# A change to a kernel

A Trainium2 kernel in raw Bass. Each change is traced through the code before it is run; then its result is given, and at the end why.

## The inputs

From the reference program:

~~~python
kernel_name = 'mk_metaformer_d2_conv_nhwc768_r4_6e9143'
~~~

The reference program's inputs, by name, type and shape:

~~~text
x: float32 [8, 16, 16, 192]
L0_conv_w_qkv: float32 [576, 192]
L0_conv_b_qkv: float32 [576]
L0_conv_w_proj: float32 [192, 192]
L0_conv_b_proj: float32 [192]
L0_ffn_Wg: float32 [32, 192]
L0_ffn_e_bias: float32 [32]
L0_ffn_W_gate_up: float32 [32, 192, 928]
L0_ffn_W_down: float32 [32, 464, 192]
L0_ffn_Wsg: float32 [192, 928]
L0_ffn_Wsu: float32 [192, 928]
L0_ffn_Wsd: float32 [928, 192]
L1_conv_Wq: float32 [192, 192]
L1_conv_bq: float32 [192]
L1_conv_Wk: float32 [192, 192]
L1_conv_bk: float32 [192]
L1_conv_Wv: float32 [192, 192]
L1_conv_bv: float32 [192]
L1_conv_Wo: float32 [192, 192]
L1_conv_bo: float32 [192]
L1_ffn_norm1_w: float32 [192]
L1_ffn_w_qkv: float32 [192, 288]
L1_ffn_w_out: float32 [192, 192]
L1_ffn_norm2_w: float32 [192]
L1_ffn_w_router: float32 [192, 16]
L1_ffn_w_gate_up: float32 [16, 192, 768]
L1_ffn_w_down: float32 [16, 384, 192]
~~~

## The kernel

This version passes the check below. Parts that the changes do not touch are left out, as marked.

~~~python
from contextlib import ExitStack
import numpy as np
import concourse.bass as bass
from concourse import mybir
P = 128
B, IMG, C = 8, 16, 192
NT = B * IMG * IMG // P
TOK = NT * P
NH, HD = 12, 16
WIN = 7
KC, KP, KH = 2, C // 2, C - P
E0, I0, IS0, TOP0, CAP = 32, 464, 928, 6, 48
SLOT = 64
NPAIR = E0 // 2
# ... lines 15 to 17 left out
E1, FF, NKV = 16, 384, 3
REP = NH // NKV
DC1 = FF // P
NSORT = 2 * TOK // P + E1
KW0 = 11 * IMG
BIG = 3.0e38
NEG = -1.0e30
RING = 5
REG = TOK // P
NBLOCK = E1 * REG + 1
WRING = 6
TURN = 12
WSLOTS = TURN
TILES = (2 * TOK + E1 * (P - 1)) // P
LAST = TILES - (NSORT // TURN - 1) * TURN
EARLY = 12
TOKC, FIRST, ROW1 = C + KH, C + KH + 1, C + KH + 2
# ... lines 35 to 41 left out
I32 = mybir.dt.int32
# ... lines 43 to 46 left out
CF = {}
CB = {}
def _lay(table, items):
    at = 0
    for name, n in items:
        table[name] = (at, n)
# ... lines 53 to 59 stand in the diff
    f = np.zeros((P, NCF), np.float32)
    b = np.zeros((P, NCB), np.float32)
    p = np.arange(P)
    def put(arr, table, name, val):
        at, n = table[name]
        arr[:, at:at + n] = np.asarray(val, np.float32).reshape(P, n) if np.ndim(val) > 1 else val
    put(f, CF, "ident", np.eye(P))
    put(f, CF, "iota_slot", np.arange(CAP))
    put(f, CF, "iota_tok", np.arange(P))
    s = np.arange(2)[None, :, None] * P + p[:, None, None]
    inv = (1.0 / np.float32(10000.0) ** (np.arange(0, HD, 2, dtype=np.float32) / HD)).astype(np.float32)
    ang = (s.astype(np.float32) * inv[None, None, :]).astype(np.float32)
    put(f, CF, "cos", np.concatenate([np.cos(ang), np.cos(ang)], 2).reshape(P, -1))
    put(f, CF, "sin", np.concatenate([np.sin(ang), np.sin(ang)], 2).reshape(P, -1))
    put(f, CF, "tiles", np.arange(16) * P)
    put(f, CF, "sorted", np.arange(NSORT))
    put(f, CF, "half", np.stack([p < SLOT, p >= SLOT], 1))
    put(f, CF, "neg", np.repeat([-0.5, 1e-6, 1e-5], 2))
    put(f, CF, "back", -P)
# ... lines 79 to 85 stand in the diff
    put(b, CB, "identb", np.eye(P))
    put(b, CB, "tri", (p[:, None] < p[None, :]))
    put(b, CB, "ones", 1.0)
    start = np.clip(np.arange(IMG) - WIN // 2, 0, IMG - WIN)
    axis, token = np.arange(IMG)[None, None, :], np.arange(2)[None, :] * P + p[:, None]
    lies, sees_n, sees_w = (np.zeros((P, 2, 2, IMG)) for _ in range(3))
    for n, at in enumerate((token // IMG, token % IMG)):
        lies[:, :, n] = axis == at[:, :, None]
        first = start[at][:, :, None]
        sees_n[:, :, n] = np.where((axis >= first) & (axis < first + WIN), 0.0, NEG)
    sees_w[:, :, 0] = np.where(lies[:, :, 0] > 0, 0.0, NEG)
    put(b, CB, "lies", lies.reshape(P, -1))
    put(b, CB, "sees_n", sees_n.reshape(P, -1))
    put(b, CB, "sees_w", sees_w.reshape(P, -1))
    c0 = np.where(p[:, None] >= p[None], 0.0, NEG)
    put(b, CB, "mask_c0", np.tile(c0, (1, 4)))
    k2 = np.arange(2 * P)
    put(b, CB, "mask_c1", np.tile(np.where(P + p[:, None] >= k2[None], 0.0, NEG), (1, 2)))
    put(b, CB, "tokinfo", np.stack([np.zeros(P), p, np.ones(P), np.ones(P), p, np.ones(P)], 1))
# ... lines 105 to 148 left out
def build(nc, d, out):
    ctx = ExitStack()
    with ctx:
        def sb(name, shape, dt=F32):
            return ctx.enter_context(nc.sbuf_tensor(name, shape, dt))
# ... lines 154 to 157 left out
        def cst(name):
            at, n = CF[name]
            return cf[:, at:at + n]
# ... lines 161 to 163 left out
        ident = cst("ident")
        x_all = sb("x_all", [P, NT, C])
        m_rows2 = sb("m_rows2", [P, 2, 2, ROW1])
        mask12_all = sb("mask12_all", [P, NT, 2, E1], BF16)
        before_all = sb("before_all", [P, NT + 1, E1], BF16)
        w12_all = sb("w12_all", [P, NT, 2])
# ... lines 170 to 178 left out
        R = sb("R", [P, RALL])
# ... lines 180 to 189 left out
        ring = [carve(GUW0 + DNW0, False) for _ in range(2)]
# ... lines 191 to 193 left out
        def half(k):
# ... lines 195 to 257 left out
        ids_f = sb("ids_f", [P, NPAIR])
        ids_i = sb("ids_i", [P, NPAIR], I32)
# ... lines 260 to 267 left out
        xs_words = sb("xs_words", [P, WRING * ROW1])
        xs = xs_words[:, 0:2 * C].rearrange("p (r c) -> p r c", r=2)
        xf = xs_words[:, :].rearrange("p (r c) -> p r c", r=WRING)
        qk_window = R[:, 0:4 * NH * HD].rearrange("p (r e) -> p r e", e=HD)
        at = 4 * NH * HD
        u_all = R[:, at:at + NT * C].rearrange("p (n c) -> p n c", n=NT)
        at += NT * C
# ... lines 275 to 286 left out
        y_back = R[:, at:at + 2 * NT * C].rearrange("p (k n c) -> p k n c", k=2, n=NT)
        at += WSLOTS * W1
        assert at <= RALL - 4 * FF
        rope_c = xs_words[:, 0:15 * HD].rearrange("p (h e) -> p h e", e=HD)
        rope_s = sb("rope_s", [P, 15, HD])[:, :, :]
        v_causal = sb("v_causal", [P, 2, NKV, HV])
# ... lines 293 to 299 stand in the diff
        cmp3 = sb("cmp3", [P, NSORT, E1])
        slot_g = sb("slot_g", [P, 2, E1])
        slot_m = sb("slot_m", [P, 3, 2, E1])
        slots = sb("slots", [P, 3, 2])
        slots2 = sb("slots2", [P, 2, 2, 2], I32)
        tile_e = sb("tile_e", [P, NSORT])
        tile_ei = sb("tile_ei", [P, NSORT], I32)
# ... lines 307 to 313 stand in the diff
        early = sb("early", [P, E1 + 2])
        ahead_by = sb("ahead_by", [P, E1])
        h1 = R[:, RALL - 4 * FF:RALL].rearrange("p (r f) -> p r f", r=4)
        BK = [ctx.enter_context(nc.psum_tensor(f"bank{j}", [P, 512], F32)) for j in range(8)]
        S0, S1, T0, T1, O0, O1, M0, M1 = BK
        PT, OB = [T0, T1], [O0, O1]
        LOGITS, RANKS = M1[:, 2 * C:2 * C + 2 * E1], M1[:, 2 * C + 2 * E1:2 * C + 4 * E1]
        TOTAL = M1[:, 2 * C + 4 * E1:2 * C + 5 * E1]
        def score_bank(a, u):
            return ((S0, M0, S1) if a is CAUSAL else (S0, S1, M0))[u % 3]
        POS, IDS = 2 * C, 2 * C + 2 * E0
        GU = [(S0, S1), (O0, O1)]
        GATE = [(T0, T1), (O0, O1), (S0, S1)]
# ... lines 327 to 333 stand in the diff
            if name not in S:
                S[name] = sem(name)
            return S[name]
# ... lines 337 to 352 left out
            eng.wait_ge(psem(name, a), count(a, name, i, k))
        for n in ("cf_loaded", "cb_loaded", "x0_loaded", "x1_loaded", "x_loaded", "wqkv_loaded", "wproj_loaded", "router_loaded",
                  "shared_loaded", "wsd_loaded", "wc_loaded",
# ... lines 356 to 366 stand in the diff
            s(f"b_rows{j}")
        for j in range(WSLOTS):
            s(f"weights{j}")
# ... lines 370 to 372 left out
        for j in range(WRING):
# ... lines 374 to 403 left out
        def piece_cols(pieces, width):
            order = sorted(range(len(pieces)), key=lambda c: -pieces[c][1])
# ... lines 406 to 419 left out
        def split_qk(a, i, link):
# ... lines 421 to 425 left out
            def part(side, at, n=1):
                r0, rows = ((q0, nq), (k0, nk), (row0, nq + nk))[side]
                return qk_parts[:, r0:r0 + rows, at:at + n, :]
            def one(side, at, n=1):
                return part(side, at, n).rearrange("p r s e -> p r (s e)")
            def first():
# ... lines 432 to 438 left out
            def last():
                link.inc(nc.vector.tensor_tensor(one(0, 4), fq, one(0, 1), ALU.subtract))
                link(nc.vector.tensor_tensor(one(1, 5), fk, one(1, 1), ALU.subtract))
# ... lines 442 to 444 left out
            def places_k():
                nc.vector.tensor_copy(one(1, 2), one(1, 1))
                nc.vector.tensor_copy(part(1, 3, 2), part(1, 0).to_broadcast([P, nk, 2, HD])).then_inc(psem("parts"), 1)
            return [first,
                    lambda: link(nc.vector.tensor_tensor(f, f, one(2, 0), ALU.subtract)),
                    lambda: link(nc.vector.tensor_copy(one(2, 1), f)),
                    last, places_q, places_k]
        def sight(side, a):
            for t in range(2):
                r0 = qk_rows(a, t)[side]
                name = "lies" if side else "sees_n" if a is NEIGH else "sees_w"
                nc.vector.tensor_copy(qk_parts[:, r0:r0 + NH, 6:8, :].rearrange("p r s e -> p r (s e)"),
                                      cstb(name, t * 2 * HD, 2 * HD).unsqueeze(1).to_broadcast([P, NH, 2 * HD]))
# ... lines 458 to 576 left out
        def attention_dve(dve, a, i, link, between={}):
# ... lines 578 to 607 left out
        def attention_act(act, a, i, before={}, last=lambda: None, turned=lambda: None):
# ... lines 609 to 651 left out
        def transpose_rows(rows, first, second):
            nc.tensor.transpose(M0[:, first:first + P], rows[:, 0:P], ident)
            for k in range(2):
                ins = nc.tensor.matmul(M0[half(k), second:second + P], rows[:, P:C], ident, start=True, stop=True)
            return ins
        def rows_of(k, t):
            return slice(0, P) if k == 0 else half(t)
        def transpose_pair(pe, src, bank=M0):
# ... lines 660 to 664 left out
        def copy_pair(dst, bank=M0):
            return nc.scalar.activation(dst[:, :, :], bank[0:KP, :].rearrange("p (k t) -> p k t", k=KC), ACT.Copy)
        def qk_banks(a, i):
            return enumerate((S0, S1) if a is NEIGH or i == 0 else (M0, M1) if i == 1 else (O1, O1))
        def v_bank(a, i, t):
            return OB[t][:, 0:C] if a is NEIGH or i == 0 else (M1 if i == 1 else O1)[:, t * C:(t + 1) * C]
        def conv_qk_pe(pe, a, src, w, i, tiles=(0, 1)):
            for t, bank in qk_banks(a, i):
                if t not in tiles:
# ... lines 674 to 689 left out
        def conv_qk_dve(dve, a, brow, i, tiles=(0, 1)):
            dst = qk_window if a is WINDOW else qk
            for t, bank in qk_banks(a, i):
                if t not in tiles:
# ... lines 694 to 708 left out
        def turns(eng, n, body, first=0):
            with eng.Fori(first, n - 1) as i:
                body(i, True)
            body(n - 1, False)
        def tile_x(i, t):
            return x_all[:, bass.ds(2 * i + t, 1), :].rearrange("p a c -> p (a c)")
        def image_x(i):
            return x_all[:, bass.ds(2 * i, 2), :]
        def two(psum_cols):
            return psum_cols.rearrange("p (t c) -> p t c", t=2)
        def add_bias(link, i):
            link(nc.vector.tensor_tensor(image_x(i), image_x(i),
                                         brow[:, 3 * C:4 * C].unsqueeze(1).to_broadcast([P, 2, C]), ALU.add))
        def ln_stats(link, i, ready, mv=mean_var):
# ... lines 723 to 729 left out
        def ln_apply(dst, i, mv=mean_var, rs=rstd):
            for t in range(2):
                ins = nc.vector.tensor_scalar(dst[:, t, 0:C], tile_x(i, t), mv[:, t, 0:1], rs[:, t:t + 1],
                                              ALU.subtract, ALU.mult)
            return ins
        sx = sorted_x[0:NBLOCK * P, :].rearrange("(n p) c -> n p c", p=P)
        sz = sorted_x[0:E1 * REG * P, :].rearrange("(i n p) c -> i p n c", i=B, p=P)
        ty = [token_y[k * TOK:(k + 1) * TOK, :].rearrange("(n p) c -> p n c", p=P) for k in range(2)]
# ... lines 738 to 741 left out
        def _(sp):
# ... lines 743 to 754 left out
            sp.dma_start(x_all[:, 4:NT, :], x_d[:, 4:NT, :]).then_inc(s("x_loaded"), 16)
# ... lines 756 to 758 left out
                sp.dma_start(ring_dn[j % RING], d["ffn0_dn"][j]).then_inc(s(f"weights{RING + j % RING}"), 16)
            for j in range(2):
                load_gate_up(j)
                load_down(j)
# ... lines 763 to 776 stand in the diff
                load_gate_up(j)
                load_down(j)
            for j0 in range(RING, NPAIR, 2):
# ... lines 780 to 783 left out
                for j in range(j0, last):
                    sp.wait_ge(s("b_y"), (j - RING) // 2 + 1)
# ... lines 786 to 788 left out
            def load_weights(t, j, ready=lambda: None):
                expert = sp.value_load(tile_ei[0:1, bass.ds(t, 1)], min_val=0, max_val=E1 - 1)
                ready()
                sp.dma_start(w1_ring[j], d["ffn1_w"][bass.ds(expert, 1)].rearrange("a p w -> (a p) w"))\
                    .then_inc(s(f"weights{j}"), 16)
            def load_rows(t, j, ready=lambda: None):
                block = sp.value_load(tile_bi[0:1, bass.ds(t, 1)], min_val=0, max_val=NBLOCK - 1)
                ready()
                sp.dma_start(xf[:, j, :], sx[bass.ds(block, 1)].rearrange("a p c -> (a p) c"))\
                    .then_inc(s(f"f_loaded{j}"), 16)
            sp.wait_ge(s("e_tiles"), 1)
            load_weights(0, 0)
            sp.wait_ge(s("scattered0"), 64 * (B // 2))
            sp.wait_ge(s("scattered1"), 64 * (B // 2 - 1))
            for t in (0, 1):
                load_rows(t, t)
            for t in (1, 2):
                load_weights(t, t)
            for t in (2, 3):
                load_rows(t, t)
            load_weights(3, 3)
            for t in (4, 5):
                load_rows(t, t)
# ... lines 812 to 818 stand in the diff
                rows_ahead(t, t)
            sp.wait_ge(s("e_tiles"), 2)
            sp.wait_ge(s("scattered1"), 64 * (B // 2))
            def f_body(n, more, first=False):
                for j in range(0, TURN, 2):
                    for r in range(2):
                        if (more or j + r + 4 + WRING < LAST) and (j or not first):
                            rows_ahead(n * TURN + j + r + 4, (j + r + 4) % WRING)
                    for r in range(2):
                        t = n * TURN + j + r
                        if more:
# ... lines 830 to 837 stand in the diff
                for k in range(2):
                    sp.dma_start(y_back[:, k, n0:n1, :], ty[k][:, n0:n1, :]).then_inc(s(f"back{b}"), 16)
            o = out.rearrange("(n p) c -> p n c", p=P)
            for n in range(NT):
                sp.wait_ge(s("g_out"), n + 1)
                sp.dma_start(o[:, n, :], x_all[:, n, :]).then_inc(s("stored"), 16)
            sp.wait_ge(s("stored"), 16 * NT)
        @block.gpsimd
        def _(pool):
            def root(link, src, eps, dst=rstd):
                link(nc.gpsimd.tensor_tensor(dst[:, :], src, cst("neg")[:, eps:eps + 2], ALU.add))
                return nc.gpsimd.tensor_tensor(dst[:, :], dst[:, :], cst("neg")[:, 0:2], ALU.pow)
# ... lines 850 to 855 left out
            def a_body(i, more):
                link = Links(pool, s("a_pool"), i, 2)
                link.base = link.base + 1
                if more:
                    a_root(link, 2 * i + 2, EPS6)
                    a_root(link, 2 * i + 3, EPS5)
# ... lines 862 to 868 stand in the diff
                                        in_offset=bass.IndirectOffsetOnAxis(ids_i[:, j:j + 1], 0))\
                    .then_inc(s(f"b_rows{j // 2}"), 16)
            pool.wait_ge(s("a_done"), B + 1)
# ... lines 872 to 882 left out
            def c_onehot(i, t):
                for j in range(NPAIR):
                    ins = nc.gpsimd.tensor_scalar(comb_s[i % 2][:, t, j, :], cst("iota_tok"), ids_rel[:, j:j + 1], None,
# ... lines 886 to 888 left out
                link(nc.gpsimd.tensor_tensor(ids_rel[:, :], ids_rel[:, :], cst("back").to_broadcast([P, NPAIR]),
                                             ALU.add))
            def c_scatter(m):
                pool.wait_ge(s("c_slots"), m + 1)
                for k in range(2):
                    for t in range(2):
                        pool.indirect_dma_start(out=sorted_x[:, :],
                                                out_offset=bass.IndirectOffsetOnAxis(slots_i(m)[:, k, t:t + 1], 0),
# ... lines 897 to 899 left out
            pool.wait_ge(s("b_y"), 6)
# ... lines 901 to 904 left out
            pool.wait_ge(s("zeroed"), 16 * (B + 1))
            for i in range(-1, B):
# ... lines 907 to 919 left out
                if i >= 2:
                    c_scatter(i - 2)
                if 0 <= i < B - 3:
# ... lines 923 to 942 stand in the diff
                act.wait_ge(s("a_xT"), k)
                copy_pair(headT, S0).then_inc(s("a_xTc"), 1)
            a_head(0, 1)
            run(qk_copies_act(act, NEIGH, 0))
            def a_body(i, more):
                attention_act(act, NEIGH, i, last=lambda: a_head(i + 1, i + 2))
                act.wait_ge(s("a_tT"), i + 1)
                nc.scalar.activation(xnT_all[:, :, :], M0[:, :].rearrange("p (k t) -> p k t", k=KC), ACT.Copy)\
                    .then_inc(s("a_tTc"), 1)
                act.wait_ge(s("a_logits"), i + 1)
                nc.scalar.activation(expl[:, :, :], two(M1[:, 0:2 * E0]), ACT.Exp, scale=-1.0).then_inc(s("a_expl"), 1)
# ... lines 954 to 959 left out
                nc.scalar.activation(scratch[:, 12:13], cst("neg")[:, 0:1], ACT.Exp)
# ... lines 961 to 963 left out
            def b_rows(jj):
                act.wait_ge(s("b_xT"), jj + 1)
                nc.scalar.activation(xsT[:, :, :, :], M0[:, :].rearrange("p (r k t) -> p r k t", r=2, k=KC),
                                     ACT.Copy).then_inc(s("b_xTc"), 1)
# ... lines 968 to 978 left out
            def w_head(m):
                act.wait_ge(s("w_xT"), m + 1)
                copy_pair(headT, O1 if m > 1 else (S0, M1)[m]).then_inc(s("w_xTc"), 1)
            def c_head(m):
                act.wait_ge(s("c_xT"), m + 1)
                copy_pair(xcT, M0 if m else O0).then_inc(s("c_xTc"), 1)
            def m_head(m):
                act.wait_ge(s("m_xT"), m + 1)
                copy_pair(mT, M1).then_inc(s("m_xTc"), 1)
# ... lines 988 to 1048 left out
            def f_rows(t, j):
                act.wait_ge(s("f_xT"), t + 1)
                nc.scalar.activation(xsT[:, j % 2, :, :], PT[j % 2][:, 0:2 * P].rearrange("p (k t) -> p k t", k=KC),
                                     ACT.Copy).then_inc(s("f_xTc"), 1)
            def f_silu(t, j):
                act.wait_ge(s("f_gu"), t + 1)
                nc.scalar.activation(h1[:, j % 4, :], GU[j % 2][0][:, 0:FF], ACT.Silu).then_inc(s("f_silu"), 1)
# ... lines 1056 to 1058 left out
            for t in range(2):
                f_silu(t, t)
# ... lines 1061 to 1064 left out
            def f_body(n, more):
                for j in range(0, TURN, 2):
                    t = n * TURN + j
                    for r in (2, 3):
                        if more or j + r < LAST:
                            f_silu(t + r, j + r)
                    for r in (4, 5):
                        if more or j + r < LAST:
                            f_rows(t + r, j + r)
            turns(act, NSORT // TURN, f_body)
        @block.vector
        def _(dve):
# ... lines 1077 to 1089 left out
            ahead = [("a_done", 1), ("row_stored", 16), ("b_yc", 1), ("f_yc", 2)]
# ... lines 1091 to 1097 left out
            dve.wait_ge(s("x0_loaded"), 16)
            run(a_norm(link, 0, 1))
            dve.wait_ge(s("cb_loaded"), 16)
            nc.vector.tensor_copy(cb[:, :], y0_words[:, 0:NCB])
# ... lines 1102 to 1109 stand in the diff
            conv_v_dve(dve, NEIGH, brow, 0)
            for side in range(2):
# ... lines 1112 to 1118 stand in the diff
            dve.wait_ge(s("x1_loaded"), 16)
            def a_tail(link, i):
                dve.wait_ge(s("a_shared"), i + 1)
                link(nc.vector.tensor_tensor(image_x(i), image_x(i), two(M1[:, 0:2 * C]), ALU.add))
                dve.wait_ge(s("a_ids"), i + 1)
                link(nc.vector.tensor_tensor(ids_acc[:, :, :], ids_acc[:, :, :],
                                             M1[:, IDS:IDS + 3 * NPAIR].rearrange("p (j n) -> p j n", n=3), ALU.add))
                link(nc.vector.tensor_scalar(tokinfo[:, :, 0], tokinfo[:, :, 0], 2.0, None, ALU.add))
                nc.vector.memset(scratch[:, 15:16], 0.0).then_inc(s("a_done"), 1)
            def a_body(i, more, first=False):
                link = Links(dve, s("a_link"), i, LINKS["A"])
                link.base = link.base + (A_FIRST if first else A_FIRST - A_TAIL)
# ... lines 1131 to 1137 left out
                if not first:
                    a_tail(link, i - 1)
                await_(dve, NEIGH, "proj", i, 1)
                link(nc.vector.tensor_tensor(image_x(i), image_x(i), two(T0[:, 0:2 * C]), ALU.add))
# ... lines 1142 to 1150 left out
                if first:
# ... lines 1152 to 1155 left out
                link(nc.vector.tensor_tensor(choice[:, :, 0, 0:E0], sig[:, :, :],
                                             ebias[:, :].unsqueeze(1).to_broadcast([P, 2, E0]), ALU.add))
# ... lines 1158 to 1176 left out
                for g in range(GP):
# ... lines 1178 to 1180 left out
                    if g == 1:
                        dve.wait_ge(s("a_pos"), i + 1)
                        link(nc.vector.tensor_tensor(pos[:, :, :], two(M1[:, POS:POS + 2 * E0]), sig[:, :, :], ALU.add))
                    if g in (1, 2):
                        t = g - 1
                        nc.vector.tensor_tensor(onehot[t][:, :, 0:CAP],
                                                cst("iota_slot").unsqueeze(1).to_broadcast([P, E0, CAP]),
                                                pos[:, t, :].unsqueeze(2).to_broadcast([P, E0, CAP]), ALU.is_equal)\
# ... lines 1189 to 1193 left out
                if more and not first:
                    link.end()
            a_body(0, True, True)
            turns(dve, B, a_body, first=1)
            dve.wait_ge(s("a_ids"), B)
            nc.vector.tensor_tensor(ids_acc[:, :, :], ids_acc[:, :, :],
                                    M1[:, IDS:IDS + 3 * NPAIR].rearrange("p (j n) -> p j n", n=3), ALU.add)\
                .then_inc(s("b_link"), 1)
            dve.wait_ge(s("b_link"), 1)
            nc.vector.scalar_tensor_tensor(ids_f[:, :], ids_acc[:, :, 0], float(P), ids_acc[:, :, 1], ALU.mult, ALU.add)\
# ... lines 1204 to 1210 stand in the diff
            def slot_weights(j0, j1, n):
                for step, ins in enumerate((
                        lambda: nc.vector.tensor_tensor(wslot[:, j0:j1, :], pair_w(j0, j1),
                                                        cst("half").unsqueeze(1).to_broadcast([P, j1 - j0, 2]), ALU.mult),
                        lambda: nc.vector.tensor_tensor(wsl[:, j0:j1], wslot[:, j0:j1, 0], wslot[:, j0:j1, 1], ALU.add),
                        lambda: nc.vector.tensor_tensor(wsl[:, j0:j1], wsl[:, j0:j1], ids_acc[:, j0:j1, 2], ALU.mult))):
                    ins().then_inc(s("b_weights"), 1)
                    dve.wait_ge(s("b_weights"), 3 * n + step + 1)
            def b_body(jj, more):
                link = Links(dve, s("b_done"), jj, LINKS["B"])
                for r in range(2):
                    dve.wait_ge(s(f"b_silu{r}"), jj + 1)
                    dve.wait_ge(s(f"b_gu{r}"), 2 * jj + 2)
                    nc.vector.tensor_tensor(h_sb[:, r, :], h_sb[:, r, :], (S1, O1)[r][:, 0:I0], ALU.mult)\
                        .then_inc(s(f"b_h{r}"), 1)
# ... lines 1226 to 1240 stand in the diff
                if jj in first_of:
                    j0, j1 = first_of[jj]
                    for n in range(j0 // 2, j1 // 2):
                        dve.wait_ge(s(f"b_rows{n}"), 32)
# ... lines 1245 to 1249 left out
            def combine(m):
                dve.wait_ge(s("c_comb"), 2 * m + 2)
                link(nc.vector.tensor_tensor(image_x(m), image_x(m), two((T1 if m == 1 else M1)[:, 0:2 * C]), ALU.add))
# ... lines 1253 to 1270 left out
            def causal_sums(m):
                await_(dve, CAUSAL, "proj", m, 1)
                link(nc.vector.tensor_tensor(image_u(m), image_u(m), two(M0[:, 0:2 * C]), ALU.add))
                u_ready()
                link(nc.vector.tensor_tensor(image_x(m), image_x(m), image_u(m), ALU.add))
            def m_rows(m):
                if m >= 2:
                    dve.wait_ge(s(f"scattered{m % 2}"), 64 * (m // 2))
                nc.vector.tensor_scalar(m_row(m)[:, :, TOKC], m_row(m)[:, :, TOKC], 4.0 * P, None, ALU.add)
                rms(1, "h", m, m_row(m), "c_mr")
            def rotate(m, t):
# ... lines 1282 to 1285 left out
                for wait, dst, tab in ((link.inc, rope_c, "cos"), (link, rope_s, "sin")):
                    wait(nc.vector.tensor_tensor(dst, raw, cst(tab)[:, t * HD:(t + 1) * HD].unsqueeze(1)
                                                 .to_broadcast([P, 15, HD]), ALU.mult))
                h = HD // 2
                for r0, h0, n in ((q0, 0, NH), (k0, NH, nk)):
                    c, sn = rope_c[:, h0:h0 + n, :], rope_s[:, h0:h0 + n, :]
                    link.inc(nc.vector.tensor_tensor(qk[:, r0:r0 + n, 0:h], c[:, :, 0:h], sn[:, :, h:HD],
                                                     ALU.subtract))
                    (link if h0 else link.inc)(nc.vector.tensor_tensor(qk[:, r0:r0 + n, h:HD], sn[:, :, 0:h],
# ... lines 1295 to 1297 left out
            def highest_logit(i):
                dve.wait_ge(s("c_logits"), i + 1)
                nc.vector.tensor_reduce(wsum[:, :, 0], two(LOGITS), AX, ALU.max, negate=True)\
# ... lines 1301 to 1337 left out
            def ranked(i):
                dve.wait_ge(s("c_rank"), i + 1)
                nc.vector.tensor_tensor(slot_g[:, :, :], two(RANKS),
                                        cst("regions").unsqueeze(1).to_broadcast([P, 2, E1]), ALU.add)\
                    .then_inc(s("c_ranked"), 1)
            def sorted_rows(i):
# ... lines 1344 to 1348 left out
                link(nc.vector.tensor_tensor(slot_m[:, 2, :, :], chosen(1),
                                             cst("experts").unsqueeze(1).to_broadcast([P, 2, E1]), ALU.mult))
# ... lines 1351 to 1412 left out
            def c_causal(i):
                def window_sums():
                    await_(dve, WINDOW, "proj", i + 1, 1)
                    link(nc.vector.tensor_tensor(image_x(i + 1), image_x(i + 1),
                                                 two(projected(WINDOW, i + 1)[:, 0:2 * C]), ALU.add))
# ... lines 1418 to 1453 left out
            def elink(ins, wait=True):
                done[0] += 1
                ins.then_inc(s("e_link"), 1)
                if wait:
                    dve.wait_ge(s("e_link"), done[0])
            def upto(dst, row):
                elink(nc.vector.tensor_tensor(cmp[:, :, :], row.unsqueeze(1).to_broadcast([P, E1, E1]),
                                              cst("upto").rearrange("p (a b) -> p a b", a=E1), ALU.mult))
                elink(nc.vector.tensor_reduce(dst, cmp[:, :, :], AX, ALU.add))
            def tiles_of(kind):
                elink(nc.vector.tensor_tensor(cmp[:, :, :], counts[:, 0, :].unsqueeze(2).to_broadcast([P, E1, 16]),
                                              cst("tiles").unsqueeze(1).to_broadcast([P, E1, 16]), kind))
                elink(nc.vector.tensor_reduce(counts[:, 1, :], cmp[:, :, :], AX, ALU.add))
            def compared(n):
                elink(nc.vector.tensor_tensor(cmp2[:, 0:n, :], counts[:, 2, :].unsqueeze(1).to_broadcast([P, n, E1]),
                                              cst("sorted")[:, 0:n].unsqueeze(2).to_broadcast([P, n, E1]), ALU.is_le))
                elink(nc.vector.tensor_tensor(cmp3[:, 0:n, :], cmp2[:, 0:n, :],
                                              counts[:, 3, :].unsqueeze(1).to_broadcast([P, n, E1]), ALU.mult))
                elink(nc.vector.tensor_reduce(tile_b[:, 0:n], cmp3[:, 0:n, :], AX, ALU.add))
            def entered(t0, n):
                elink(nc.vector.tensor_reduce(tile_e[:, 0:n], cmp2[:, 0:n, :], AX, ALU.add))
                elink(nc.vector.tensor_scalar(tile_ei[:, t0:t0 + n], tile_e[:, 0:n], float(E1 - 1), None, ALU.min), False)
                nc.vector.memset(scratch[:, 9:10], 0.0).then_inc(s("e_tiles"), 1)
                elink(nc.vector.tensor_scalar(tile_n[:, t0:t0 + n], tile_e[:, 0:n], float(E1 - 1), 1.0, ALU.min, ALU.add))
            def first_full():
                dve.wait_ge(s("zeroed"), 16 * (B + 1))
                elink(nc.vector.tensor_scalar(counts[:, 0, :], TOTAL, -float(P), None, ALU.add))
                tiles_of(ALU.is_ge)
            def first_sums():
                elink(nc.vector.tensor_scalar(counts[:, 3, :], counts[:, 1, :], -1.0, float(REG), ALU.mult, ALU.add), False)
                upto(counts[:, 2, :], counts[:, 1, :])
            def first_blocks():
                compared(EARLY)
                elink(nc.vector.tensor_tensor(tile_b[:, 0:EARLY], tile_b[:, 0:EARLY], cst("sorted")[:, 0:EARLY], ALU.add))
                elink(nc.vector.tensor_scalar(tile_bi[:, 0:EARLY], tile_b[:, 0:EARLY], float(NBLOCK - 1), None, ALU.min))
            def first_done():
                elink(nc.vector.tensor_scalar(early[:, 1:E1 + 1], counts[:, 2, :], float(EARLY), None, ALU.min))
                elink(nc.vector.tensor_tensor(ahead_by[:, :], early[:, 2:E1 + 2], early[:, 1:E1 + 1], ALU.subtract))
                elink(nc.vector.tensor_scalar(ahead_by[:, :], ahead_by[:, :], float(REG), None, ALU.add))
            first_table = [first_full, first_sums, first_blocks, lambda: entered(0, EARLY), first_done]
            def rest_sums():
                elink(nc.vector.tensor_copy(counts[:, 0, :], TOTAL))
                tiles_of(ALU.is_gt)
                upto(counts[:, 2, :], counts[:, 1, :])
            def rest_blocks():
                elink(nc.vector.tensor_tensor(counts[:, 2, :], counts[:, 2, :], early[:, 1:E1 + 1], ALU.subtract), False)
                elink(nc.vector.tensor_tensor(counts[:, 3, :], ahead_by[:, :], counts[:, 1, :], ALU.subtract))
                compared(NSORT - EARLY)
            def rest_done():
                n = NSORT - EARLY
                elink(nc.vector.tensor_tensor(tile_b[:, 0:n], tile_b[:, 0:n], cst("sorted")[:, 0:n], ALU.add))
                elink(nc.vector.tensor_scalar(tile_bi[:, EARLY:NSORT], tile_b[:, 0:n], early[:, 1:2], float(NBLOCK - 1),
# ... lines 1506 to 1520 left out
                c_window(i)
                c_causal(i)
            def f_place(t, j, k):
# ... lines 1524 to 1531 stand in the diff
                dve.wait_ge(s("f_silu"), t + 1)
                nc.vector.tensor_tensor(h1[:, j % 4, :], h1[:, j % 4, :], GU[j % 2][1][:, 0:FF], ALU.mult)\
                    .then_inc(s("f_h"), 1)
            causal_sums(B - 1)
            for t in range(2):
                f_place(t, t, 0)
# ... lines 1538 to 1540 left out
            for t in range(2, 4):
                f_place(t, t, 0)
# ... lines 1543 to 1548 left out
            def f_body(n, more, first=False, mixed={}, after={}):
                for j in range(0, TURN, 2):
                    t = n * TURN + j
                    for r in (2, 3):
                        if more or j + r < LAST:
                            f_mult(t + r, j + r)
                    run(mixed.get(j, []))
                    for r in (4, 5):
                        if more or j + r < LAST:
# ... lines 1558 to 1570 stand in the diff
                   {0: [rest_sums], 2: [rest_blocks], 4: [rest_done]})
            turns(dve, NSORT // TURN, f_body, first=1)
            for b in range(BACK):
                dve.wait_ge(s(f"back{b}"), 32)
                n0, n1 = b * NT // BACK, (b + 1) * NT // BACK
                for k in range(2):
                    for n in range(n0, n1):
                        ins = nc.vector.scalar_tensor_tensor(x_all[:, n, :], y_back[:, k, n, :], w12_all[:, n, k:k + 1],
                                                             x_all[:, n, :], ALU.mult, ALU.add)
                        ins.then_inc(s("g_out" if k else "g_link"), 1)
                    if k == 0:
                        dve.wait_ge(s("g_link"), n1)
        @block.tensor
        def _(pe):
            pe.wait_ge(s("cf_loaded"), 16)
            pe.wait_ge(s("wqkv_loaded"), 32)
            def a_head(i):
                pe.wait_ge(s("a_xn"), i + 1)
                transpose_pair(pe, xn, S0).then_inc(s("a_xT"), 1)
            a_head(0)
# ... lines 1591 to 1597 stand in the diff
            project(pe, NEIGH, wproj, 0)
            pe.wait_ge(s("router_loaded"), 16 * 2)
            pe.wait_ge(s("shared_loaded"), 16)
            pe.wait_ge(s("wsd_loaded"), 16)
            def a_body(i, more):
# ... lines 1603 to 1608 left out
                ins.then_inc(s("a_tT"), 1)
# ... lines 1610 to 1612 left out
                pe.wait_ge(s("a_tTc"), i + 1)
                for t in range(2):
                    for k in range(KC):
                        rows = rows_of(k, 0)
                        ins = nc.tensor.matmul(M1[:, t * E0:(t + 1) * E0], xnT_all[rows, k, t * P:(t + 1) * P],
                                               wg0[rows, k, :], start=(k == 0), stop=(k == KC - 1))
                ins.then_inc(s("a_logits"), 1)
                def gates(g):
                    for k in range(KC):
                        for c in range(2):
                            for part in range(2):
                                rows, at = rows_of(k, part), (2 * g + c) * DP0
                                ins = nc.tensor.matmul(GATE[g % 3][part][0:DP0, c * 256:(c + 1) * 256],
                                                       wsgu[rows, 2 if k else part, at:at + DP0], xnT_all[rows, k, :],
                                                       start=(k == 0 and c == 0), stop=(k == 1 and c == 1))
                    ins.then_inc(s("a_gu"), 1)
                def positions():
                    pe.wait_ge(s("a_mask"), i + 1)
                    tri, ones = cstb("tri"), cstb("ones")
                    at = M1[:, POS:POS + E0]
                    nc.tensor.matmul(at, tri, mask_b[:, 0, :], start=True, stop=False)
                    nc.tensor.matmul(at, ones, before0[:, :], start=False, stop=True)
                    at = M1[:, POS + E0:POS + 2 * E0]
# ... lines 1636 to 1638 left out
                def slot_ids(j0, j1):
                    for j in range(j0, j1):
                        for t in range(2):
                            ins = nc.tensor.matmul(M1[:, IDS + 3 * j:IDS + 3 * j + 3],
# ... lines 1643 to 1646 left out
                def shared_down(n0, n1, bank=M1):
# ... lines 1648 to 1667 left out
                if not more:
                    slot_ids(NPAIR // 2, NPAIR)
                    pe.wait_ge(s("a_h"), GP * i + GP)
                    shared_down(0, 2 * SC, M0)
# ... lines 1672 to 1688 left out
            def b_rows(jj):
                pe.wait_ge(s(f"b_rows{jj}"), 32)
                if jj:
                    pe.wait_ge(s("b_xTc"), jj)
                for r in range(2):
                    ins = transpose_rows(slot_row(2 * jj + r)[:, 0:C], r * 256, r * 256 + P)
                ins.then_inc(s("b_xT"), 1)
            def b_gate_up(jj):
                for r in range(2):
# ... lines 1698 to 1700 left out
                    if r == 0:
                        pe.wait_ge(s("b_xTc"), jj + 1)
                    banks = ((S0, S1), (O0, O1))[r]
                    for part, bank in enumerate(banks):
                        for h in range(2):
                            nc.tensor.matmul(bank[half(h), 0:I0], xsT[:, r, 0, half(h)],
                                             w[:, (2 * h + part) * I0:(2 * h + part + 1) * I0],
# ... lines 1708 to 1717 left out
            def b_body(jj, more):
# ... lines 1719 to 1726 left out
                pe.wait_ge(s("b_yc"), jj + 1)
# ... lines 1728 to 1738 left out
                ins.then_inc(s("b_y"), 1)
# ... lines 1740 to 1743 left out
            pe.wait_ge(s("b_done"), LINKS["B"] * (NPAIR // 2))
# ... lines 1745 to 1762 left out
            def m_head(m):
                pe.wait_ge(s("c_mr"), m + 1)
                if m + 3 < B:
                    pe.wait_ge(s("w_var"), m + 4)
                transpose_pair(pe, m_row(m), M1).then_inc(s("m_xT"), 1)
# ... lines 1768 to 1898 left out
            def f_xT(t, j, k):
                pe.wait_ge(s(f"f_loaded{j % WRING}"), 16 * k + 16)
# ... lines 1901 to 1903 left out
                ins.then_inc(s("f_xT"), 1)
            def f_gate_up(t, j, n, tiles=2):
# ... lines 1906 to 1914 left out
                for r in range(tiles):
# ... lines 1916 to 1921 left out
                    ins.then_inc(s("f_gu"), 1)
            def f_down(t, j, tiles):
                for r in range(tiles):
# ... lines 1925 to 1928 left out
                    ins.then_inc(s("f_y"), 1)
            for t in range(2):
                f_xT(t, t, 0)
            pe.wait_ge(s("f_xTc"), 2)
# ... lines 1933 to 1937 left out
            def f_body(n, more, mixed={}, behind={}):
                for j in range(0, TURN, 2):
                    t = n * TURN + j
                    tiles, ahead = [2 if more else min(2, LAST - at) for at in (j, j + 2)]
                    pe.wait_ge(s("f_h"), t + tiles)
                    run(mixed.get(j, []))
                    if ahead > 0:
                        pe.wait_ge(s("f_xTc"), t + 2 + ahead)
                        f_gate_up(t + 2, j + 2, n, ahead)
                    for r in (4, 5):
                        if more or j + r < LAST:
                            f_xT(t + r, j + r, n * (TURN // WRING) + (j + r) // WRING)
                    run(behind.get(j, []))
                    pe.wait_ge(s("f_yc"), t + 2)
                    f_down(t, j, tiles)
# ... lines 1953 to 1976 left out
        return np.ascontiguousarray(np.broadcast_to(np.concatenate(vs)[None], (P, sum(len(v) for v in vs))))
    even_odd = np.concatenate([np.arange(0, HD, 2), np.arange(1, HD, 2)])
    order = [h * HD + even_odd for h in range(NH + NKV)] + [np.arange((NH + NKV) * HD, (NH + 2 * NKV) * HD)]
# ... lines 1980 to 2011 left out
~~~

## The check

Each version is built for the chip and then run in the instruction-level simulator with its race detector on. The run must end, and the outputs must be finite and agree with the reference within bounds. A version can fail by a data race, a semaphore race, a deadlock, NaN or inf, wrong values, a read of memory that it has not written, or a refusal by the build. The simulator fills memory that was never written with NaN and refuses most reads of bytes that still belong to an earlier tile.

## Change 1, to the kernel above

~~~diff
--- before.py
+++ after.py
@@ -53,7 +53,7 @@
         at += n
     return at
 NCF = _lay(CF, [("ident", P), ("iota_slot", CAP), ("iota_tok", P), ("cos", 2 * HD), ("sin", 2 * HD),
-                ("tiles", 16), ("sorted", NSORT), ("half", 2), ("neg", 6), ("back", 1), ("place", NT + 2), ("experts", E1), ("spread", P), ("regions", E1), ("limit", 2), ("upto", E1 * E1)])
+                ("tiles", 16), ("sorted", NSORT), ("half", 2), ("neg", 6), ("back", 1), ("place", NT + 2), ("experts", E1), ("spread", P), ("regions", E1), ("limit", 4), ("upto", E1 * E1)])
 NCB = _lay(CB, [("identb", P), ("tri", P), ("ones", P), ("lies", 4 * HD), ("sees_n", 4 * HD), ("sees_w", 4 * HD),
                 ("mask_c0", 512), ("mask_c1", 512), ("tokinfo", 6)])
 def constants():
@@ -79,7 +79,7 @@
     put(f, CF, "place", np.arange(NT + 2)[None, :] * P + p[:, None])
     put(f, CF, "experts", 1 + np.arange(E1))
     put(f, CF, "regions", TOK * np.arange(E1))
-    put(f, CF, "limit", 2 * TOK + np.arange(2)[None, :] * P + p[:, None])
+    put(f, CF, "limit", 2 * TOK + np.arange(4)[None, :] * P + p[:, None])
     e = np.arange(E1)
     put(f, CF, "upto", np.tile((e[None, :] <= e[:, None]).reshape(1, -1), (P, 1)))
     put(f, CF, "spread", (p[:, None] % 32 == HD) & (p[:, None] // 32 == p[None] // 32))
@@ -293,7 +293,7 @@
         xsT = sb("xsT", [P, 2, KC, P])
         wslot = sb("wslot", [P, NPAIR, 2])
         wsl = sb("wsl", [P, NPAIR])
-        y_f = sb("y_f", [P, 2, C])
+        y_f = sb("y_f", [P, 4, C])
         counts = sb("counts", [P, 6, E1])
         cmp = sb("cmp", [P, E1, 16])
         cmp2 = sb("cmp2", [P, NSORT, E1])
@@ -307,7 +307,7 @@
         tile_b = sb("tile_b", [P, NSORT])
         tile_bi = sb("tile_bi", [P, NSORT], I32)
         empty = cmp2[:, :, :].rearrange("p a b -> p (a b)")[:, 0:ROW1]
-        place_i = sb("place_i", [P, 2], I32)
+        place_i = sb("place_i", [P, 4], I32)
         second = sb("second", [P, WRING])
         places = sb("places", [P, WRING])
         tile_n = sb("tile_n", [P, NSORT])
@@ -327,7 +327,7 @@
         GP = SC // 2
         rows0 = nc.dram_tensor("rows0", [TOK, C + E0], F32)
         sorted_x = nc.dram_tensor("sorted_x", [(NBLOCK + 4) * P, ROW1], F32)
-        token_y = nc.dram_tensor("token_y", [2 * TOK + 2 * P, C], F32)
+        token_y = nc.dram_tensor("token_y", [2 * TOK + 4 * P, C], F32)
         rows0_t = rows0[:, :].rearrange("(i t p) c -> i p t c", t=2, p=P)
         S = {}
         def s(name):
@@ -356,11 +356,11 @@
                   "wf_loaded", "row_stored", "set",
                   "a_var", "a_rstd", "a_xn", "a_tn", "a_xT", "a_xTc", "a_logits", "a_expl", "a_mask", "a_pos",
                   "a_onehot", "a_ids", "a_gu", "a_silu", "a_h", "a_shared", "a_row", "a_link", "a_pool", "a_done",
-                  "b_idf", "b_weights", "b_link", "b_done",
+                  "b_weights", "b_link", "b_done",
                   "c_onehot", "c_comb", "c_link", "c_var", "c_u", "c_ss", "c_rstd", "c_xn", "c_xT", "c_xTc",
-                  "c_mr", "a_tT", "a_tTc", "b_xT", "b_xTc", "b_y", "b_yc", "f_xT", "f_xTc", "f_y", "f_yc", "f_gu", "f_silu", "f_h", "f_link", "f_stored0", "f_stored1",
+                  "c_mr", "a_tT", "a_tTc", "b_xT", "b_xTc", "b_y", "b_yc", "f_xT", "f_xTc", "f_y", "f_yc", "f_gu", "f_silu", "f_h", "f_stored0", "f_stored1", "f_stored2", "f_stored3",
                   "c_logits", "c_negmax", "c_expl", "c_pool", "c_masks", "c_rank", "c_ranked", "c_slots", "c_done", "w_var", "w_rstd", "w_xn", "w_xT", "w_xTc", "c_raw", "m_xT", "m_xTc",
-                  "e_link", "e_tiles", "scattered0", "scattered1", "zeroed", "f_place", "f_go", "e_empty", "g_link", "g_out", "stored",
+                  "e_link", "e_tiles", "scattered0", "scattered1", "zeroed", "f_place", "f_go", "g_link", "g_out", "stored",
                   "back0", "back1", "back2", "back3"):
             s(n)
         for j in range(NPAIR // 2):
@@ -763,14 +763,14 @@
             for dst, src in ((wqkvf, chunked(d["L1_ffn_w_qkv"])), (wof, chunked(d["L1_ffn_w_out"])),
                              (norm_w, d["norm_w"]), (wr1, chunked(d["L1_ffn_w_router"]))):
                 sp.dma_start(dst[:, :, :], src).then_inc(s("wf_loaded"), 16)
-            sp.wait_ge(s("set"), 1)
+            sp.wait_ge(s("set"), 2)
             sp.dma_start(sx[NBLOCK - 1], empty).then_inc(s("zeroed"), 16)
             with sp.Fori(0, B) as i:
+                sp.dma_start(sz[bass.ds(i, 1)].rearrange("a p n c -> (a p) n c"),
+                             empty.unsqueeze(1).to_broadcast([P, E1 * REG // B, ROW1])).then_inc(s("zeroed"), 16)
                 sp.wait_ge(s("a_row"), i + 1)
                 sp.dma_start(rows0_t[bass.ds(i, 1), :, :, :].rearrange("a p t c -> (a p) t c"), row0)\
                     .then_inc(s("row_stored"), 16)
-                sp.dma_start(sz[bass.ds(i, 1)].rearrange("a p n c -> (a p) n c"),
-                             empty.unsqueeze(1).to_broadcast([P, E1 * REG // B, ROW1])).then_inc(s("zeroed"), 16)
             for j, ready in ((2, lambda: await_(sp, NEIGH, "proj", B - 1, 1)), (3, lambda: sp.wait_ge(s("a_h"), GP * B)),
                              (4, lambda: sp.wait_ge(s("a_shared"), B))):
                 ready()
@@ -812,7 +812,7 @@
             for t in (4, 5):
                 load_weights(t, t)
             def rows_ahead(t, j):
-                load_rows(t + WRING, j, lambda: (sp.wait_ge(s("f_xT"), t + 1), sp.wait_ge(s("f_place"), t + 1)))
+                load_rows(t + WRING, j, lambda: (sp.wait_ge(s("f_xT"), t + 1), sp.wait_ge(s("f_place"), 2 * t + 2)))
             sp.wait_ge(s("c_u"), nth_square("h", B - 1))
             for t in range(WRING):
                 load_weights(t + WRING, t + WRING)
@@ -830,8 +830,8 @@
                             load_weights(t + WSLOTS, j + r, lambda: sp.wait_ge(s("f_y"), t + 1))
             f_body(0, True, True)
             turns(sp, NSORT // TURN, f_body, first=1)
-            for r in range(2):
-                sp.wait_ge(s(f"f_stored{r}"), 16 * ((TILES + 1 - r) // 2))
+            for r in range(4):
+                sp.wait_ge(s(f"f_stored{r}"), 16 * ((TILES + 3 - r) // 4))
             sp.wait_ge(s(f"weights{WSLOTS - 1}"), w1_loaded(WSLOTS - 1) + 16 * (NSORT // WSLOTS))
             for b in range(BACK):
                 n0, n1 = b * NT // BACK, (b + 1) * NT // BACK
@@ -862,7 +862,7 @@
                 else:
                     a_root(link, 2 * i + 2, EPS5)
             turns(pool, B, a_body)
-            pool.wait_ge(s("b_idf"), 1)
+            pool.wait_ge(s("b_link"), 3)
             pool.wait_ge(s("row_stored"), 16 * B + 16)
             for j in range(NPAIR):
                 pool.indirect_dma_start(out=slot_row(j), out_offset=None, in_=rows0[:, :],
@@ -923,20 +923,21 @@
                     c_onehot(i + 3, 1)
             c_scatter(B - 2)
             c_root("h", B - 1)
-            def f_body(n, tiles):
-                for r in range(tiles):
-                    t = 2 * n + r
+            def f_body(n, r0, r1):
+                for r in range(r0, r1):
+                    t = 4 * n + r
                     pool.wait_ge(s("f_yc"), t + 3)
                     nc.gpsimd.tensor_tensor(scratch[:, 25:26], cst("back"), cst("back"), ALU.add).then_inc(s("f_go"), 1)
                     pool.indirect_dma_start(out=token_y[:, :],
                                             out_offset=bass.IndirectOffsetOnAxis(place_i[:, r:r + 1], 0),
                                             in_=y_f[:, r, :], in_offset=None).then_inc(s(f"f_stored{r}"), 16)
                     pool.wait_ge(s("f_go"), t + 1)
-            f_body(0, 2)
+            f_body(0, 0, 2)
             c_scatter(B - 1)
-            with pool.Fori(1, TILES // 2) as n:
-                f_body(n, 2)
-            f_body(TILES // 2, TILES % 2)
+            f_body(0, 2, 4)
+            with pool.Fori(1, TILES // 4) as n:
+                f_body(n, 0, 4)
+            f_body(TILES // 4, 0, TILES % 4)
         @block.scalar
         def _(act):
             def a_head(i, k):
@@ -1102,8 +1103,8 @@
             nc.vector.tensor_copy(tokinfo[:, :, :], y0_words[:, CB["tokinfo"][0]:NCB].rearrange("p (t n) -> p t n", t=2))
             for b in range(2):
                 nc.vector.tensor_scalar(m_row(b)[:, :, TOKC], cst("place")[:, 0:2], 2.0 * P * (b - 2), None, ALU.add)
-            nc.vector.memset(empty, 0.0).then_inc(s("e_empty"), 1)
-            dve.wait_ge(s("e_empty"), 1)
+            nc.vector.memset(empty, 0.0).then_inc(s("set"), 1)
+            dve.wait_ge(s("set"), 1)
             nc.vector.tensor_copy(empty[:, TOKC:TOKC + 1], cst("place")[:, NT + 1:NT + 2]).then_inc(s("set"), 1)
             dve.wait_ge(s("wqkv_loaded"), 32)
             conv_qk_dve(dve, NEIGH, brow, 0)
@@ -1112,7 +1113,7 @@
                 sight(side, NEIGH)
             run(split_qk(NEIGH, 0, link))
             link.end()
-            dve.wait_ge(s("set"), 1)
+            dve.wait_ge(s("set"), 2)
             nc.vector.memset(onehot[0][:, :, :], 0.0)
             nc.vector.memset(onehot[1][:, :, :], 0.0)
             run(qk_copies_dve(dve, NEIGH, 0))
@@ -1204,7 +1205,7 @@
                 .then_inc(s("b_link"), 1)
             dve.wait_ge(s("b_link"), 2)
             nc.vector.tensor_copy(ids_rel[:, :], ids_f[:, :])
-            nc.vector.tensor_copy(ids_i[:, :], ids_f[:, :]).then_inc(s("b_idf"), 1)
+            nc.vector.tensor_copy(ids_i[:, :], ids_f[:, :]).then_inc(s("b_link"), 1)
             dve.wait_ge(s("a_shared"), B)
             nc.vector.tensor_tensor(x_all[:, 2 * B - 2:2 * B, :], x_all[:, 2 * B - 2:2 * B, :], two(M0[:, 0:2 * C]), ALU.add)\
                 .then_inc(s("a_done"), 1)
@@ -1226,15 +1227,15 @@
                 dve.wait_ge(s("b_hT1"), jj + 1)
                 nc.vector.tensor_copy(hTs[0:DP0, 1, :], PT[1][0:DP0, :]).then_inc(s("b_hTc1"), 1)
                 dve.wait_ge(s("b_y"), jj + 1)
-                link(nc.vector.tensor_tensor(y_f[:, :, :], two(M1[:, 0:2 * C]),
+                link(nc.vector.tensor_tensor(y_f[:, 0:2, :], two(M1[:, 0:2 * C]),
                                              wsl[:, bass.ds(2 * jj, 2)].unsqueeze(2).to_broadcast([P, 2, C]), ALU.mult))
                 def part(k):
                     return y0_all[:, bass.ds(2 * jj, 2), k, :]
                 nc.vector.memset(scratch[:, 14:15], 0.0).then_inc(s("b_yc"), 1)
-                link(nc.vector.tensor_copy(part(0), y_f[:, :, :]))
-                link(nc.vector.tensor_tensor(y_f[:, :, :], y_f[:, :, :], part(0), ALU.subtract))
-                link(nc.vector.tensor_copy(part(1), y_f[:, :, :]))
-                link(nc.vector.tensor_tensor(part(2), y_f[:, :, :], part(1), ALU.subtract))
+                link(nc.vector.tensor_copy(part(0), y_f[:, 0:2, :]))
+                link(nc.vector.tensor_tensor(y_f[:, 0:2, :], y_f[:, 0:2, :], part(0), ALU.subtract))
+                link(nc.vector.tensor_copy(part(1), y_f[:, 0:2, :]))
+                link(nc.vector.tensor_tensor(part(2), y_f[:, 0:2, :], part(1), ALU.subtract))
                 link.end()
             first_of = {0: (0, 2), 1: (2, HP), HP // 2: (HP, NPAIR)}
             for jj in range(NPAIR // 2):
@@ -1524,8 +1525,8 @@
                 x, at = xf[:, j % WRING, :], slice(j % WRING, j % WRING + 1)
                 dve.wait_ge(s(f"f_loaded{j % WRING}"), 16 * k + 16)
                 nc.vector.tensor_tensor(second[:, at], x[:, FIRST:FIRST + 1], tile_n[:, bass.ds(t, 1)], ALU.not_equal)\
-                    .then_inc(s("f_link"), 1)
-                dve.wait_ge(s("f_link"), t + 1)
+                    .then_inc(s("f_place"), 1)
+                dve.wait_ge(s("f_place"), 2 * t + 1)
                 nc.vector.scalar_tensor_tensor(places[:, at], second[:, at], float(TOK), x[:, TOKC:TOKC + 1],
                                                ALU.mult, ALU.add).then_inc(s("f_place"), 1)
             def f_mult(t, j):
@@ -1558,13 +1559,14 @@
                             f_place(t + r, j + r, n * (TURN // WRING) + (j + r) // WRING)
                     tiles = 2 if more else min(2, LAST - j)
                     for r in range(tiles):
-                        if not first or j:
-                            dve.wait_ge(s(f"f_stored{r}"), 16 * (n * (TURN // 2) + j // 2))
-                        dve.wait_ge(s("f_place"), t + r + 1)
-                        nc.vector.tensor_tensor(place_i[:, r:r + 1], places[:, (j + r) % WRING:(j + r) % WRING + 1],
-                                                cst("limit")[:, r:r + 1], ALU.min)
+                        q = (j + r) % 4
+                        if not first or j >= 4:
+                            dve.wait_ge(s(f"f_stored{q}"), 16 * (n * (TURN // 4) + j // 4))
+                        dve.wait_ge(s("f_place"), 2 * (t + r) + 2)
+                        nc.vector.tensor_tensor(place_i[:, q:q + 1], places[:, (j + r) % WRING:(j + r) % WRING + 1],
+                                                cst("limit")[:, q:q + 1], ALU.min)
                     dve.wait_ge(s("f_y"), t + tiles)
-                    nc.vector.tensor_copy(y_f[:, 0:tiles, :], two(M0[:, 0:2 * C])[:, 0:tiles, :])\
+                    nc.vector.tensor_copy(y_f[:, j % 4:j % 4 + tiles, :], two(M0[:, 0:2 * C])[:, 0:tiles, :])\
                         .then_inc(s("f_yc"), tiles)
                     run(after.get(j, []))
             f_body(0, True, True, {0: [lambda: weights(B - 1), lambda: ranked(B - 1), lambda: sorted_rows(B - 1)]},
@@ -1591,7 +1593,7 @@
             pe.wait_ge(s("a_xTc"), 1)
             conv_qk_pe(pe, NEIGH, headT, wqkv, 0)
             conv_v_pe(pe, NEIGH, headT, wqkv, 0)
-            pe.wait_ge(s("set"), 1)
+            pe.wait_ge(s("set"), 2)
             transpose_qk(pe, NEIGH, 0)
             attention_pe(pe, NEIGH, 0, {(NEIGH.n, "transposed"): lambda: a_head(1)})
             pe.wait_ge(s("wproj_loaded"), 16)
~~~

### Trace

1. The diff in order.
- `limit` goes from 2 to 4 columns: 2*TOK + q*P + p for q = 0..3.
- `y_f` becomes [P, 4, C], `place_i` [P, 4], and `token_y` gains 2P spare rows.
- Semaphores `b_idf`, `e_empty` and `f_link` go; `f_stored2` and `f_stored3` come.
- SP waits `set` 2, and the `sz` zeroing DMA moves ahead of the `a_row` wait.
- `rows_ahead` waits `f_place` 2t+2, and the final store waits cover four semaphores.
- Pool waits `b_link` 3 in place of `b_idf` 1, and its F loop runs four slots per trip.
- DVE increments `set` for the memset of `empty`, and DVE and PE wait `set` 2.
- The `ids_i` copy increments `b_link`.
- The B stage uses `y_f[:, 0:2]`.
- `f_place` increments twice per tile.
- The F loop uses slot q = (j + r) % 4.

2. Constants. TOK = 8*256 = 2048, NT = 16, and NSORT = 32 + 16 = 48. TILES = (4096 + 16*127)//128 = 6128//128 = 47. LAST = 47 - 3*12 = 11. `token_y` has 4096 + 512 = 4608 rows, and the largest limit is 4096 + 384 + 127 = 4607, so the bound holds.

3. Does `set` still mean what its waiters need? DVE does `memset(empty, 0.0).then_inc(s("set"), 1)`, waits 1, then writes column TOKC and increments to 2. The printed waits on SP, PE and DVE all ask 2, so SP's DMA of `empty` reads the finished tile. At the DVE wait for 1 only the memset has incremented, so no other increment can meet it.

4. The moved zeroing. `sz` covers blocks 0..255 and `sx[NBLOCK - 1]` is block 256, so they are disjoint. Total `zeroed` is 16*9, which is what Pool's `16 * (B + 1)` asks before its scatters. `empty` aliases `cmp2`. `first_full` waits the same `zeroed` count before `compared` rewrites `cmp2`. Issuing earlier breaks neither order.

5. `b_link`. The `ids_acc` add brings it to 1, `ids_f` to 2, the `ids_i` copy to 3. Pool waits 3 before using `ids_i`, so the new wait implies the copy that the old one did.

6. `f_place` doubling. For tile t the compare brings it to 2t+1. DVE waits `2 * t + 1`, and the second instruction brings it to 2t+2. When DVE waits at 2t+1 exactly that many increments have been issued, so every earlier one must be complete. SP asks 2t+2, and the F loop asks `2 * (t + r) + 2`, both the second instruction of that tile. For t = 46 that is 94.

7. Slot arithmetic. TURN = 12 is a multiple of 4, so q = t % 4. Since j is even, (j + r)//4 = j//4.
- First trip: j = 0 and 2 skip the wait, and j = 4 waits 16 on `f_stored0` and `f_stored1` (tiles 0 and 1).
- n = 1, j = 0 waits 48: tiles 0, 4 and 8 for slot 0.
- Last trip: n = 3, j = 10, one tile, t = 46, q = 2, wait 16*(9+2) = 176. Tiles 2, 6, ..., 42 are eleven.

The copy goes to `y_f[:, 2:3]`, the same slot that Pool reads.

8. Pool. Tiles 0 and 1 run, then `c_scatter(B - 1)`, then tiles 2 and 3, the loop 4..43, then `f_body(11, 0, 3)` for 44..46. `f_yc` starts at 2 from the `ahead` list, so t + 3 counts tile t's copy, up to 49 for t = 46. SP's finals are (50, 49, 48, 47)//4 = 12, 12, 12, 11, matching the tiles per slot. Only one DMA per slot is in flight, so each `f_stored` wait is exact. No deadlock shows: DVE waits on stores four tiles back, which Pool has already been released to issue.

9. The scattered rows. Four stores may now be outstanding. Are their `token_y` rows disjoint? Real rows have distinct places. Padding rows come from `empty`: its TOKC column is `cst("place")[:, NT + 1:NT + 2]` = 17*128 + p = 2176 + p, and its FIRST column is 0. `tile_n` is at least 1, so `not_equal` gives 1 and `places` = 2048 + 2176 + p = 4224 + p.

10. The minimum with `limit` then gives:
- q = 0: min(4224 + p, 4096 + p) = 4096 + p
- q = 1: 4224 + p
- q = 2: min(4224 + p, 4352 + p) = 4224 + p
- q = 3: min(4224 + p, 4480 + p) = 4224 + p

So the two new limits never bind on a padding row. Slots 1, 2 and 3 send padding of partition p to one DRAM row. With two slots the values 4096 + p and 4224 + p were distinct.

11. Does anything order those writes? Take t = 41, 42, 43 (q = 1, 2, 3). Pool issues each after `f_yc` and waits only `f_go`, which its own small add raises, not the store. Before the pair 42, 43, DVE waits `f_stored2` and `f_stored3` for tiles 38 and 39, not `f_stored1` for tile 41. Between 42 and 43 there is no wait at all. The Trainium skill's DMA page says that two DMAs through the same engine are not ordered in their writes, and that only the completion semaphore gives an order; Pool issuing them all is no substitute.

12. Do padding rows meet at the same p? With c tokens an expert leaves 128*ceil(c/128) - c padding rows at the end of its last tile, so the high partitions are padding. The 47 tiles are the worst case. With ordinary counts the sum of the ceilings is lower, near 40. Later tiles clamp to block NBLOCK - 1 = 256, wholly `empty`, so every p collides among neighbouring tail tiles. The clamp is printed for the early tiles and, cut short, for the rest. Partial tiles of adjacent experts can collide as well.

13. Effect on values. `ty` covers only rows 0..4095, so rows from 4224 on are never loaded into `y_back`. The collision cannot change the output; it is only an unordered pair of writes to the same DRAM bytes.

14. Remaining places. `y_f[:, 0:2]` in the B stage matches the two-tile shape, and slots 2 and 3 are written by the DVE copy before the DMA reads them. `place_i[:, q]` is written before the copy that raises `f_yc`, and is not rewritten until that slot's store completes. SBUF growth is 1536 bytes for `y_f` and 16 for the others; the total cannot be formed from the printed lines. Semaphores fall by one.

15. Weighing. Counts, slots and waits close. The fault is the sentinel in `empty`, still NT + 1, which caps padding at 4224 + p and makes slots 1, 2 and 3 share rows while their stores are unordered. It should be met as a write-write race on `token_y`. The remaining doubt is whether the detector resolves indirect rows; the separate `limit` columns suggest that such overlaps matter.

Verdict before the run: it fails with a data race (chance of passing: 27 in 100).

### Result

The version failed with a data race.

~~~text
RaceCondition: Single-core race (core 0)
WRITE(token_y) without proper synchronization with prior op WRITE(token_y) that updates f_stored1 to 64, but this WRITE only waited on f_stored1 >= 48. Both are SDMA packets (numbered per (queue, engine) ring, over the whole run, in the order their producers registered them): prior is packet #61 on SWDGE queue 0 (qPoolDynamic) engine 8; current is packet #62 on SWDGE queue 0 (qPoolDynamic) engine 8: same ring (engine 8), but no packet from #61 up to (not including) #62 carries DMB or WB, and a bit on the later packet itself orders nothing before it. Remedy: DMB or WB on the earlier packet (or  [cut]
Prior Instruction I-2125 :  PL DMACopy out=[dt.float32@token_y_set:[[192, 4608], [1, 192]]] in=[dt.float32@y_f_set+192:[[768, 128], [1, 192]], dt.int32@place_i_set+1:[[4, 128], [1, 1]], R[Pool_last_index_2123]] queue=qPoolDynamic mode=Copy oob_is_err=True cce_op=AluOpType.bypass single_packet=False ant_dge_precooked=False  update:S[f_stored1]+=16
Current Instruction I-2135 :  PL DMACopy out=[dt.float32@token_y_set:[[192, 4608], [1, 192]]] in=[dt.float32@y_f_set+384:[[768, 128], [1, 192]], dt.int32@place_i_set+2:[[4, 128], [1, 1]], R[Pool_last_index_2133]] queue=qPoolDynamic mode=Copy oob_is_err=True cce_op=AluOpType.bypass single_packet=False ant_dge_precooked=False  update:S[f_stored2]+=16
~~~

## Trying a fix

Step 10 found it. `f_stored1` reaching 64 is slot 1's fourth store, tile 13; the current `f_stored2` write is likely tile 14; 48 covers only tile 9. The sentinel must reach every limit; copying `limit` column 3 does so without widening `place`. The message's remedy is cut.

~~~diff
--- before.py
+++ after.py
@@ -1106,5 +1106,5 @@
             nc.vector.memset(empty, 0.0).then_inc(s("set"), 1)
             dve.wait_ge(s("set"), 1)
-            nc.vector.tensor_copy(empty[:, TOKC:TOKC + 1], cst("place")[:, NT + 1:NT + 2]).then_inc(s("set"), 1)
+            nc.vector.tensor_copy(empty[:, TOKC:TOKC + 1], cst("limit")[:, 3:4]).then_inc(s("set"), 1)
             dve.wait_ge(s("wqkv_loaded"), 32)
             conv_qk_dve(dve, NEIGH, brow, 0)
~~~

Padding now holds 4480 + p, and adding TOK gives 6528 + p, so each slot's minimum returns its own limit: 4096, 4224, 4352 or 4480 plus p. The largest row is 4607 of 4608. Stores of one slot stay ordered by its `f_stored` wait. No space or count changes. What remains is a later fault the race hid, perhaps in the doubled `f_place` counts or the final waits, or a left-out reader of the sentinel. Chance of passing: 87 in 100.

The patched version passed the check.

The pass confirms that distinct spare rows per slot remove the reported overlap; on a chip the patched version was not run. It cures the fault, adds no wait, and keeps the four slots and their overlap. "48 covers only tile 9" is too narrow: 48 counts slot 1's stores of tiles 1, 5 and 9. "The sentinel must reach every limit" asks more than the code does: the sentinel plus `TOK` must reach them, so 2432 + p in the column would have been enough. Whether a left-out line reads the sentinel stays unseen; the printed lines show no other place to mend.

## Why change 1 failed

The rule is that scatter stores that nothing orders must name disjoint rows. Even within one ring a later write is not ordered after an earlier write, and `f_go` follows a small add rather than the store.

The two-slot kernel was protected because its sentinel plus `TOK` reached its highest limit, so the two slots' padding went to 4096 + p and 4224 + p.

On a chip the order would be open, but `ty` reads only rows 0 to 4095, so by the code no output is harmed.

The trace in hindsight. Steps 9 to 11 decided it and hold, except that step 11's "no wait at all" between 42 and 43 is true only of waits on a store: Pool waits `f_go` and `f_yc` there, and neither counts a store. Recounted against the code, the 47 tiles, the waits 48 and 176, the finals 12, 12, 12, 11 and the last row 4607 hold too.

Step 12 overreaches: with "every p collides among neighbouring tail tiles" it takes in slot 0, whose padding at 4096 + p meets no other slot's. It also rests on a cut clamp line and a guess near 40 tiles. Its partial-tile case likely gives the reported pair, rather than the fully empty tail.

Step 15's doubt is settled: the printed access spans all 4608 rows, yet changing only the sentinel in the patched version made the check pass, so the detector tells indirect rows apart. No second fault showed.

To carry over. When scatter stores get more rotating slots with a spare row range each, recompute the padding rows' destination for every slot through the clamp: the place computed from the sentinel, here the sentinel plus `TOK`, must be at least the highest slot's limit, or slots whose stores are unordered write the same rows.
